# A change to a kernel

A Trainium2 kernel in Tile for eight cores. Each change is traced through the code before it is run; then its result is given, and at the end why.

## The inputs

From the reference program:

~~~python
kernel_name = 'mk_seq_preln_d1_jaxref_r8_008e20'
~~~

The reference program's inputs, by name, type and shape, before any split over the cores:

~~~text
L0_attn_x: bfloat16 [32, 256, 128]
L0_attn_W_in: bfloat16 [512, 128]
L0_attn_conv_w: bfloat16 [256, 1, 4]
L0_attn_conv_b: bfloat16 [256]
L0_attn_W_gate: bfloat16 [96, 256]
L0_attn_W_delta: bfloat16 [256, 64]
L0_attn_delta_bias: bfloat16 [256]
L0_attn_A_log: bfloat16 [256, 16]
L0_attn_D: bfloat16 [256]
L0_attn_W_out: bfloat16 [128, 256]
L0_ffn_gate_w: bfloat16 [8, 128]
L0_ffn_w_gate: bfloat16 [8, 128, 176]
L0_ffn_w_up: bfloat16 [8, 128, 176]
L0_ffn_w_down: bfloat16 [8, 176, 128]
L0_ffn_sw_gate: bfloat16 [128, 352]
L0_ffn_sw_up: bfloat16 [128, 352]
L0_ffn_sw_down: bfloat16 [352, 128]
~~~

## The kernel

This version passes the check below. Lines that stand in the diff are not repeated here, as marked.

~~~python
import numpy as np
import ml_dtypes
import concourse.bass as bass
from concourse import mybir
from concourse.kernels.custom_comms.mesh import tile_mesh_allgather_device
ALU = mybir.AluOpType
AF = mybir.ActivationFunctionType
BF = mybir.dt.bfloat16
F32 = mybir.dt.float32
AX = mybir.AxisListType.X
CORES = ("core_a", "core_b", "hbm")
GROUPS = [list(range(8))]
H2 = 2
NG = 2
S = 16
E = 8
FE = 176
NF = E * FE
NSH = 352
def input_shard_spec():
    return {"L0_attn_x": (CORES, None, None)}
def kernel(tc, ins, outs):
    nc = tc.nc
    out = outs[0][:, :, :]
    V, G, A, PE, SP = nc.vector, nc.gpsimd, nc.scalar, nc.tensor, nc.sync
    I = {k[3:]: v[(slice(None),) * len(v.shape)] for k, v in ins.items()}
    x_d = I["attn_x"]
    cst = np.zeros((128, 192), np.float32)
    cst[:, :128] = np.eye(128)
    cst[:, 128:] = np.tile(np.eye(64), (2, 1))
    cst_d = nc.inline_tensor(cst.astype(ml_dtypes.bfloat16), name="cst")
# ... lines 32 to 38 stand in the diff
        tc.tile_pool(name="psy", bufs=2, space=bass.MemoryType.PSUM) as py,
# ... lines 40 to 52 stand in the diff
        win = wp.tile([128, 4, 128], BF, name="win")
        A.dma_start(out=win[:], in_=I["attn_W_in"].rearrange("(a p) d -> p a d", p=128))
        cw = wp.tile([128, 2, 4], BF, name="cw")
        A.dma_start(out=cw[:], in_=I["attn_conv_w"].rearrange("(a p) o k -> p a (o k)", p=128))
        wg_ = wp.tile([96, 256], BF, name="wgate")
        SP.dma_start(out=wg_[:], in_=I["attn_W_gate"])
        wd_ = wp.tile([128, 2, 64], BF, name="wdelta")
        SP.dma_start(out=wd_[:], in_=I["attn_W_delta"].rearrange("(a p) r -> p a r", p=128))
        rows = wp.tile([1, 2, 256], BF, name="rows")
        SP.dma_start(out=rows[:, 0, :], in_=I["attn_conv_b"].unsqueeze(0))
        SP.dma_start(out=rows[:, 1, :], in_=I["attn_delta_bias"].unsqueeze(0))
        alog = wp.tile([128, 2, S], BF, name="alog")
# ... lines 65 to 135 stand in the diff
            e0 = (128 * j) // FE
            e1 = (128 * j + 127) // FE
            if e0 == e1:
                segs.append([(e0, None)])
            else:
# ... lines 141 to 201 stand in the diff
                    PE.matmul(pz[:], wz[:, a, m * 128:(m + 1) * 128], u[g][:, a], start=(a == 0), stop=False)
# ... lines 203 to 354 stand in the diff
~~~

## The check

Each version is built for the chip and then run in the instruction-level simulator with its race detector on. The run must end, and the outputs must be finite and agree with the reference within bounds. A version can fail by a data race, a semaphore race, a deadlock, NaN or inf, wrong values, a read of memory that it has not written, or a refusal by the build. The simulator fills memory that was never written with NaN and refuses most reads of bytes that still belong to an earlier tile. Tile gives a tile its slot at its first write; tiles of one tag take their slots in the order in which the code first writes them, while other ready work may be reordered; a deadlock over slots is found when the kernel is built. The race detector takes semaphore waits and drains, with what follows from them, as order. Queue order serves between TensorE's matmuls and transposes, except in the row-tile case below; on another engine it does not order a compute instruction's write after an earlier compute instruction's read, whatever the distance. It also counts as data races, when nothing orders them, two engines on one PSUM bank and 32-partition quadrant, reads included; two matmuls from different row tiles of one tiling mode into one bank and quadrant; and two Pool instructions in which different Q7 cores both read or both write the same 16 partitions, the cores being counted from each operand's start partition. A wait on an engine's compute instruction covers its earlier compute instructions. Most reads of SBUF or PSUM bytes last written under another tensor's name are refused, padding included.

## Change 1, to the kernel above

~~~diff
--- before.py
+++ after.py
@@ -32,7 +32,7 @@
     with (
         tc.tile_pool(name="w", bufs=1) as wp,
         tc.tile_pool(name="act", bufs=1) as ap,
-        tc.tile_pool(name="rot", bufs=4) as rp,
+        tc.tile_pool(name="rot", bufs=2) as rp,
         tc.tile_pool(name="dr", bufs=1, space=bass.MemoryType.DRAM) as dp,
         tc.tile_pool(name="psx", bufs=2, space=bass.MemoryType.PSUM) as px,
         tc.tile_pool(name="psm", bufs=4, space=bass.MemoryType.PSUM) as pm,
@@ -40,13 +40,12 @@
     ):
         def mm_bank(name, dt=F32, cols=512):
             return pm.tile([128, cols], dt, name=name, tag="mm")
-        xt = []
-        for g in range(NG):
-            t = wp.tile([128, 4, 128], BF, name=f"x{g}")
+        xt = [wp.tile([128, 4, 128], BF, name=f"x{g}") for g in range(NG)]
+        def load_x(g):
             for q in range(2):
-                SP.dma_start(out=t[64 * q:64 * q + 64],
-                             in_=x_d[2 * g + q].rearrange("(b p) d -> p b d", p=64))
-            xt.append(t)
+                SP.dma_start(out=xt[g][64 * q:64 * q + 64].rearrange("p b d -> p (b d)"),
+                             in_=x_d[2 * g + q].rearrange("(t b) d -> t (b d)", b=4))
+        load_x(0)
         cs = wp.tile([128, 192], BF, name="cs")
         A.dma_start(out=cs[:], in_=cst_d[:, :])
         ident = cs[:, :128]
@@ -65,71 +64,106 @@
         A.dma_start(out=alog[:], in_=I["attn_A_log"].rearrange("(a p) s -> p a s", p=128))
         dsk = wp.tile([128, 2], BF, name="dsk")
         A.dma_start(out=dsk[:], in_=I["attn_D"].rearrange("(a p) -> p a", p=128))
+        load_x(1)
         wo_ = wp.tile([128, 256], BF, name="wout")
         SP.dma_start(out=wo_[:], in_=I["attn_W_out"])
         gw_ = wp.tile([8, 128], BF, name="gw")
         SP.dma_start(out=gw_[:], in_=I["ffn_gate_w"])
-        wg = wp.tile([128, NF + NSH], BF, name="wg")
+        xr = []
+        for n in range(4):
+            t = wp.tile([128, 2, 128], BF, name=f"xr{n}")
+            SP.dma_start(out=t[:].rearrange("p c d -> p (c d)"), in_=x_d[n].rearrange("(t c) d -> t (c d)", c=2))
+            xr.append(t)
+        wg = wp.tile([128, 14 * 128], BF, name="wg")
+        wu = wp.tile([128, 14 * 128], BF, name="wu")
+        wdn = wp.tile([128, 14, 128], BF, name="wdn")
+        G.memset(wg[:, NF + NSH:], 0.0)
+        G.memset(wu[:, NF + NSH:], 0.0)
+        G.memset(wdn[96:, 13, :], 0.0)
         SP.dma_start(out=wg[:, :NF].rearrange("d (e f) -> d e f", e=E),
                      in_=I["ffn_w_gate"].rearrange("e d f -> d e f"))
-        SP.dma_start(out=wg[:, NF:], in_=I["ffn_sw_gate"])
-        wu = wp.tile([128, NF + NSH], BF, name="wu")
+        SP.dma_start(out=wg[:, NF:NF + NSH], in_=I["ffn_sw_gate"])
         SP.dma_start(out=wu[:, :NF].rearrange("d (e f) -> d e f", e=E),
                      in_=I["ffn_w_up"].rearrange("e d f -> d e f"))
-        SP.dma_start(out=wu[:, NF:], in_=I["ffn_sw_up"])
-        wdn = wp.tile([128, 14, 128], BF, name="wdn")
+        SP.dma_start(out=wu[:, NF:NF + NSH], in_=I["ffn_sw_up"])
         SP.dma_start(out=wdn[:, :11, :], in_=I["ffn_w_down"].rearrange("e f d -> (e f) d")
                      .rearrange("(j p) d -> p j d", p=128))
         SP.dma_start(out=wdn[:, 11:13, :], in_=I["ffn_sw_down"][:256].rearrange("(j p) d -> p j d", p=128))
         SP.dma_start(out=wdn[:96, 13, :], in_=I["ffn_sw_down"][256:])
+        xnT = [ap.tile([128, 2, 259], BF, name=f"xnT{g}") for g in range(NG)]
+        u = [ap.tile([128, 2, 512], BF, name=f"u{g}") for g in range(NG)]
+        so = [ap.tile([128, 2, 2, 256], BF, name=f"so{g}") for g in range(NG)]
+        dl = [ap.tile([128, 2, 512], BF, name=f"dl{g}") for g in range(NG)]
+        du = [ap.tile([128, 2, 512], BF, name=f"du{g}") for g in range(NG)]
+        duT = [ap.tile([128, 4, 2, 128], BF, name=f"duT{g}") for g in range(NG)]
+        dgb = [ap.tile([128, 4, S, 64], BF, name=f"dgb{g}") for g in range(NG)]
+        cbc = [ap.tile([128, 2, S, 256], BF, name=f"cbc{g}") for g in range(NG)]
+        yg = [ap.tile([128, 2, 256], BF, name=f"yg{n}") for n in range(4)]
+        for g in range(NG):
+            G.memset(xnT[g][:, :, 0:3], 0.0)
         ones = wp.tile([1, 512], BF, name="ones")
         V.memset(ones[:], 1.0)
         npow = wp.tile([128, 4], F32, name="npow")
         V.memset(npow[:], -0.5)
-        cwf = wp.tile([128, 2, 4], F32, name="cwf")
-        V.tensor_copy(out=cwf[:], in_=cw[:])
+        def nat(ap_):
+            return ap_.rearrange("p (b q t) -> p q b t", b=4, q=2)
+        def tim(ap_):
+            return ap_.rearrange("p q (t b) -> p q b t", b=4)
+        def ln_stats(src, nb):
+            st = rp.tile([128, nb, 6], F32, name="st")
+            mv = rp.tile([128, nb, 2], F32, name="mv")
+            for b in range(nb):
+                V.bn_stats(out=st[:, b, :], in_=src[:, b, :])
+            for b in range(nb):
+                V.bn_aggr(out=mv[:, b, :], in_=st[:, b, :])
+            ve = rp.tile([128, nb], F32, name="ve")
+            V.tensor_scalar(out=ve[:], in0=mv[:, :, 1], scalar1=1e-5, scalar2=None, op0=ALU.add)
+            rs = rp.tile([128, nb], F32, name="rs")
+            G.tensor_tensor(out=rs[:], in0=ve[:], in1=npow[:, :nb], op=ALU.pow)
+            return mv, rs
         wint = wp.tile([128, 4, 256], BF, name="wint")
-        for a in range(2):
-            ps = mm_bank("ps_wint")
-            dg = rp.tile([128, 4, 128], BF, name="dgk", bufs=2)
-            for k in range(4):
-                V.tensor_scalar(out=dg[:, k, :], in0=ident, scalar1=cwf[:, a, k:k + 1], scalar2=None, op0=ALU.mult)
-            PE.matmul(ps[:], win[:, a, :], dg[:].rearrange("p k h -> p (k h)"), start=True, stop=True)
-            A.copy(wint[:, :, a * 128:(a + 1) * 128], ps[:].rearrange("p (k h) -> p k h", k=4))
         wot = wp.tile([128, 2, 128], BF, name="wot")
-        pt = mm_bank("pt1", BF, 1024)
-        for a in range(2):
-            PE.transpose(pt[:, a * 128:(a + 1) * 128], win[:, 2 + a, :], ident)
-        for a in range(2):
-            PE.transpose(pt[:, 256 + a * 96:256 + a * 96 + 96], wg_[:, a * 128:(a + 1) * 128], ident[:96, :96])
-        for a in range(2):
-            PE.transpose(pt[:, 512 + a * 128:512 + (a + 1) * 128], wo_[:, a * 128:(a + 1) * 128], ident)
-        PE.transpose(pt[:, 768:776], gw_[:], ident[:8, :8])
-        A.copy(wot[:], pt[:, :256].rearrange("p (a h) -> p a h", a=2))
         wbc = wp.tile([128, 2, 32], BF, name="wbc")
-        A.copy(wbc[:], pt[:, 256:448].rearrange("p (a h) -> p a h", a=2)[:, :, 64:96])
+        wz = wp.tile([128, 2, 256], BF, name="wz")
+        nega = wp.tile([128, 2, S], F32, name="nega")
+        ddiag = wp.tile([128, 2, 128], BF, name="ddiag")
+        def prep_in():
+            cwf = wp.tile([128, 2, 4], F32, name="cwf")
+            V.tensor_copy(out=cwf[:], in_=cw[:])
+            for a in range(2):
+                ps = mm_bank("ps_wint")
+                dg = rp.tile([128, 4, 128], BF, name="dgk")
+                for k in range(4):
+                    V.tensor_scalar(out=dg[:, k, :], in0=ident, scalar1=cwf[:, a, k:k + 1], scalar2=None, op0=ALU.mult)
+                PE.matmul(ps[:], win[:, a, :], dg[:].rearrange("p k h -> p (k h)"), start=True, stop=True)
+                A.copy(wint[:, :, a * 128:(a + 1) * 128], ps[:].rearrange("p (k h) -> p k h", k=4))
+        def prep_gate():
+            pt2 = mm_bank("pt2", BF, 1024)
+            for a in range(2):
+                PE.transpose(pt2[:64, a * 128:(a + 1) * 128], wd_[:, a, :], ident)
+            for a in range(2):
+                PE.transpose(pt2[:, 256 + a * 96:256 + a * 96 + 96], wg_[:, a * 128:(a + 1) * 128], ident[:96, :96])
+            for a in range(2):
+                PE.transpose(pt2[:, 512 + a * 128:512 + (a + 1) * 128], win[:, 2 + a, :], ident)
+            wdt = wp.tile([64, 256], BF, name="wdt")
+            V.tensor_copy(out=wdt[:], in_=pt2[:64, :256])
+            V.tensor_copy(out=wbc[:], in_=pt2[:, 256:448].rearrange("p (a h) -> p a h", a=2)[:, :, 64:96])
+            V.tensor_copy(out=wot[:], in_=pt2[:, 512:768].rearrange("p (a h) -> p a h", a=2))
+            psd = mm_bank("psd")
+            for a in range(2):
+                PE.matmul(psd[:, a * 256:(a + 1) * 256], wg_[:64, a * 128:(a + 1) * 128], wdt[:], start=True, stop=True)
+            A.copy(wz[:], psd[:].rearrange("p (a h) -> p a h", a=2))
+            A.activation(nega[:], alog[:], AF.Exp)
+            V.tensor_scalar(out=nega[:], in0=nega[:], scalar1=-1.0, scalar2=None, op0=ALU.mult)
+        def prep_d():
+            dskf = wp.tile([128, 2], F32, name="dskf")
+            V.tensor_copy(out=dskf[:], in_=dsk[:])
+            for a in range(2):
+                V.tensor_scalar(out=ddiag[:, a, :], in0=ident, scalar1=dskf[:, a:a + 1], scalar2=None, op0=ALU.mult)
         wout = wp.tile([128, 2, 128], BF, name="woutT")
-        V.tensor_copy(out=wout[:], in_=pt[:, 512:768].rearrange("p (a h) -> p a h", a=2))
-        gwt = wp.tile([128, 8], BF, name="gwt")
-        V.tensor_copy(out=gwt[:], in_=pt[:, 768:776])
-        pt2 = mm_bank("pt2", BF, 1024)
-        for a in range(2):
-            PE.transpose(pt2[:64, a * 128:(a + 1) * 128], wd_[:, a, :], ident)
-        wdt = wp.tile([64, 256], BF, name="wdt")
-        V.tensor_copy(out=wdt[:], in_=pt2[:64, :256])
-        psd = mm_bank("psd")
-        for a in range(2):
-            PE.matmul(psd[:, a * 256:(a + 1) * 256], wg_[:64, a * 128:(a + 1) * 128], wdt[:], start=True, stop=True)
-        wz = wp.tile([128, 2, 256], BF, name="wz")
-        A.copy(wz[:], psd[:].rearrange("p (a h) -> p a h", a=2))
-        dskf = wp.tile([128, 2], F32, name="dskf")
-        V.tensor_copy(out=dskf[:], in_=dsk[:])
-        ddiag = wp.tile([128, 2, 128], BF, name="ddiag")
-        for a in range(2):
-            V.tensor_scalar(out=ddiag[:, a, :], in0=ident, scalar1=dskf[:, a:a + 1], scalar2=None, op0=ALU.mult)
-        nega = wp.tile([128, 2, S], F32, name="nega")
-        A.activation(nega[:], alog[:], AF.Exp)
-        V.tensor_scalar(out=nega[:], in0=nega[:], scalar1=-1.0, scalar2=None, op0=ALU.mult)
+        gwc = wp.tile([128, 2, 8], BF, name="gwc")
+        wog = wp.tile([128, 2, 2, 8], BF, name="wog")
+        xrT = wp.tile([128, 4, 2, 128], BF, name="xrT")
         segs = []
         nsplit = 0
         for j in range(11):
@@ -141,61 +175,76 @@
                 segs.append([(e0, nsplit), (e1, nsplit + 1)])
                 nsplit += 2
         wuz = wp.tile([128, nsplit, 128], BF, name="wuz")
-        G.memset(wuz[:], 0.0)
-        for j in range(11):
-            for e, z in segs[j]:
-                if z is not None:
-                    lo = max(128 * j, e * FE)
-                    hi = min(128 * j + 128, (e + 1) * FE)
-                    G.tensor_copy(out=wuz[:, z, lo - 128 * j:hi - 128 * j], in_=wu[:, lo:hi])
-        xnT = [ap.tile([128, 2, 259], BF, name=f"xnT{g}") for g in range(NG)]
-        for g in range(NG):
-            G.memset(xnT[g][:, :, 0:3], 0.0)
-        u = [ap.tile([128, 2, 512], BF, name=f"u{g}") for g in range(NG)]
-        so = [ap.tile([128, 2, 2, 256], BF, name=f"so{g}") for g in range(NG)]
-        dl = [ap.tile([128, 2, 512], BF, name=f"dl{g}") for g in range(NG)]
-        du = [ap.tile([128, 2, 512], BF, name=f"du{g}") for g in range(NG)]
-        duT = [ap.tile([128, 4, 2, 128], BF, name=f"duT{g}") for g in range(NG)]
-        dgb = [ap.tile([128, 4, S, 64], BF, name=f"dgb{g}") for g in range(NG)]
-        cbc = [ap.tile([128, 2, S, 256], BF, name=f"cbc{g}") for g in range(NG)]
-        yg = [ap.tile([128, 2, 512], BF, name=f"yg{g}") for g in range(NG)]
-        def qt(ap_):
-            return ap_.rearrange("p (b q t) -> p q b t", b=4, q=2)
-        def bqt(ap_):
-            return ap_.rearrange("p (q b t) -> p q b t", b=4, q=2)
-        def layernorm(src, dst):
-            st = rp.tile([128, 4, 6], F32, name="st", bufs=2)
-            mv = rp.tile([128, 4, 2], F32, name="mv", bufs=2)
+        def prep_late():
+            gs = wp.tile([8, 1], F32, name="gs")
+            V.tensor_reduce(out=gs[:], in_=gw_[:], axis=AX, op=ALU.add)
+            V.tensor_scalar(out=gs[:], in0=gs[:], scalar1=1.0 / 128, scalar2=None, op0=ALU.mult)
+            gf = wp.tile([8, 128], F32, name="gf")
+            V.tensor_scalar(out=gf[:], in0=gw_[:], scalar1=gs[:], scalar2=None, op0=ALU.subtract)
+            gh = wp.tile([8, 2, 128], BF, name="gh")
+            V.tensor_copy(out=gh[:, 0, :], in_=gf[:])
+            V.tensor_tensor(out=gh[:, 1, :], in0=gf[:], in1=gh[:, 0, :], op=ALU.subtract)
+            pt = mm_bank("pt1", BF, 1024)
+            for a in range(2):
+                PE.transpose(pt[:, a * 128:(a + 1) * 128], wo_[:, a * 128:(a + 1) * 128], ident)
+            for i in range(2):
+                PE.transpose(pt[:, 256 + 8 * i:264 + 8 * i], gh[:, i, :], ident[:8, :8])
+            V.tensor_copy(out=wout[:], in_=pt[:, :256].rearrange("p (a h) -> p a h", a=2))
+            V.tensor_copy(out=gwc[:], in_=pt[:, 256:272].rearrange("p (i e) -> p i e", i=2))
+            pw = mm_bank("pw")
+            for a in range(2):
+                for i in range(2):
+                    PE.matmul(pw[:, a * 8:a * 8 + 8], wo_[:, a * 128:(a + 1) * 128], gwc[:, i, :], start=(i == 0), stop=(i == 1))
+            for a in range(2):
+                V.tensor_copy(out=wog[:, a, 0, :], in_=pw[:, a * 8:a * 8 + 8])
+                V.tensor_tensor(out=wog[:, a, 1, :], in0=pw[:, a * 8:a * 8 + 8], in1=wog[:, a, 0, :], op=ALU.subtract)
+            px_ = mm_bank("pxr", BF, 1024)
+            for n in range(4):
+                for c in range(2):
+                    PE.transpose(px_[:, (2 * n + c) * 128:(2 * n + c + 1) * 128], xr[n][:, c, :], ident)
+            A.copy(xrT[:].rearrange("p n c t -> p (n c t)"), px_[:])
+            G.memset(wuz[:], 0.0)
+            for j in range(11):
+                for e, z in segs[j]:
+                    if z is not None:
+                        lo = max(128 * j, e * FE)
+                        hi = min(128 * j + 128, (e + 1) * FE)
+                        G.tensor_copy(out=wuz[:, z, lo - 128 * j:hi - 128 * j], in_=wu[:, lo:hi])
+        def stage_a(g, hook=None):
+            mv, rs = ln_stats(xt[g], 4)
+            xn = rp.tile([128, 4, 128], BF, name="xn")
             for b in range(4):
-                V.bn_stats(out=st[:, b, :], in_=src[:, b, :])
-            for b in range(4):
-                V.bn_aggr(out=mv[:, b, :], in_=st[:, b, :])
-            ve = rp.tile([128, 4], F32, name="ve", bufs=2)
-            V.tensor_scalar(out=ve[:], in0=mv[:, :, 1], scalar1=1e-5, scalar2=None, op0=ALU.add)
-            rs = rp.tile([128, 4], F32, name="rs", bufs=2)
-            G.tensor_tensor(out=rs[:], in0=ve[:], in1=npow[:], op=ALU.pow)
-            for b in range(4):
-                V.tensor_scalar(out=dst[:, b, :], in0=src[:, b, :], scalar1=mv[:, b, 0:1], scalar2=rs[:, b:b + 1],
+                V.tensor_scalar(out=xn[:, b, :], in0=xt[g][:, b, :], scalar1=mv[:, b, 0:1], scalar2=rs[:, b:b + 1],
                                 op0=ALU.subtract, op1=ALU.mult)
-        def stage_a(g):
-            xn = rp.tile([128, 4, 128], BF, name="xn", bufs=2)
-            layernorm(xt[g], xn)
             tp = mm_bank("tpx", BF, 1024)
             for b in range(4):
                 PE.transpose(tp[:, b * 128:(b + 1) * 128], xn[:, b, :], ident)
-            A.copy(xnT[g][:, :, 3:].rearrange("p q (b t) -> p b q t", b=4),
-                   tp[:, :512].rearrange("p (b q t) -> p b q t", b=4, q=2))
+            A.copy(tim(xnT[g][:, :, 3:]), nat(tp[:, :512]))
+            if hook:
+                hook()
             for a in range(2):
                 pu = mm_bank("pu")
                 for k in range(4):
                     PE.matmul(pu[:], wint[:, k, a * 128:(a + 1) * 128], xnT[g][:, :, k:k + 256],
                               start=(k == 0), stop=False)
                 PE.matmul(pu[:], rows[:, 0, a * 128:(a + 1) * 128], ones[:], start=False, stop=True)
-                A.activation(qt(u[g][:, a]), bqt(pu[:]), AF.Silu)
+                A.activation(nat(u[g][:, a]), tim(pu[:].rearrange("p (q t) -> p q t", q=2)), AF.Silu)
             for a in range(2):
                 po = mm_bank("po")
                 PE.matmul(po[:], wot[:, a, :], xnT[g][:, :, 3:], start=True, stop=True)
                 A.activation(so[g][:, a], po[:].rearrange("p (q t) -> p q t", q=2), AF.Silu)
+            pb = mm_bank("pb")
+            for b in range(4):
+                for a in range(2):
+                    PE.matmul(pb[:, b * S:(b + 1) * S], u[g][:, a, b * 128:(b + 1) * 128], wbc[:, a, :16],
+                              start=(a == 0), stop=(a == 1))
+            bT = rp.tile([128, 4, S], BF, name="bT")
+            V.tensor_copy(out=bT[:], in_=pb[:, :64].rearrange("p (b s) -> p b s", b=4))
+            for b in range(4):
+                for s0, s1, eng in ((0, 4, V), (4, 16, G)) if g == 0 else ((0, 16, G),):
+                    eng.tensor_tensor(out=dgb[g][:, b, s0:s1],
+                                      in0=cs[:, 128:].unsqueeze(1).broadcast_to([128, s1 - s0, 64]),
+                                      in1=bT[:, b, s0:s1].unsqueeze(2).broadcast_to([128, s1 - s0, 64]), op=ALU.mult)
             for m in range(2):
                 pz = mm_bank("pz")
                 for a in range(2):
@@ -203,152 +252,166 @@
                 PE.matmul(pz[:], rows[:, 1, m * 128:(m + 1) * 128], ones[:], start=False, stop=True)
                 A.activation(dl[g][:, m], pz[:], AF.Softplus)
                 V.tensor_tensor(out=du[g][:, m], in0=dl[g][:, m], in1=u[g][:, m], op=ALU.mult)
+            td = mm_bank("td", BF, 1024)
+            for a in range(2):
+                for b in range(4):
+                    PE.transpose(td[:, (a * 4 + b) * 128:(a * 4 + b + 1) * 128], du[g][:, a, b * 128:(b + 1) * 128], ident)
+                V.tensor_copy(out=duT[g][:, :, a, :], in_=td[:, a * 512:(a + 1) * 512].rearrange("p (b h) -> p b h", b=4))
             pc = mm_bank("pc")
             for a in range(2):
                 PE.matmul(pc[:S, :], wbc[:, a, 16:32], u[g][:, a], start=(a == 0), stop=(a == 1))
-            csb = rp.tile([S, 512], BF, name="csb", bufs=2)
-            A.copy(csb[:], pc[:S, :])
-            cdr = dp.tile([S, 512], BF, name=f"cdr{g}")
-            SP.dma_start(out=cdr[:], in_=csb[:])
+            csb = rp.tile([S, 2, 256], BF, name="csb")
+            A.copy(tim(csb[:]), nat(pc[:S, :]))
+            cdr = dp.tile([2, S, 256], BF, name=f"cdr{g}")
+            SP.dma_start(out=cdr[:, :, :].rearrange("q s t -> s q t"), in_=csb[:])
             for q in range(2):
-                SP.dma_start(out=cbc[g][:, q].rearrange("p s (b t) -> p s b t", b=4),
-                             in_=cdr[:, :].rearrange("s (b q t) -> q s b t", b=4, q=2)[q].unsqueeze(0).broadcast_to([128, S, 4, 64]))
-            pb = mm_bank("pb")
-            for b in range(4):
-                for a in range(2):
-                    PE.matmul(pb[:, b * S:(b + 1) * S], u[g][:, a, b * 128:(b + 1) * 128], wbc[:, a, :16],
-                              start=(a == 0), stop=(a == 1))
-            bT = rp.tile([128, 4, S], BF, name="bT", bufs=2)
-            V.tensor_copy(out=bT[:], in_=pb[:, :64].rearrange("p (b s) -> p b s", b=4))
-            V.tensor_tensor(out=dgb[g][:].rearrange("p b s t -> p (b s) t"),
-                            in0=cs[:, 128:].unsqueeze(1).broadcast_to([128, 64, 64]),
-                            in1=bT[:].rearrange("p b s -> p (b s)").unsqueeze(2).broadcast_to([128, 64, 64]),
-                            op=ALU.mult)
-            td = mm_bank("td", BF, 1024)
-            for b in range(4):
-                for a in range(2):
-                    PE.transpose(td[:, (b * 2 + a) * 128:(b * 2 + a + 1) * 128],
-                                 du[g][:, a, b * 128:(b + 1) * 128], ident)
-            A.copy(duT[g][:].rearrange("p b a h -> p (b a h)"), td[:])
-        def stage_b(g, a):
-            fs = []
+                SP.dma_start(out=cbc[g][:, q], in_=cdr[q].unsqueeze(0).broadcast_to([128, S, 256]))
+        fs = {}
+        def exps(g, a):
             for s4 in range(S // 4):
-                f = rp.tile([128, 2, 4, 256], BF, name="f", bufs=5)
-                fs.append(f)
+                f = rp.tile([128, 2, 4, 256], BF, name="f", bufs=12)
+                fs[g, a, s4] = f
                 for s in range(4):
-                    A.activation(f[:, :, s, :].rearrange("p q (b t) -> p q b t", b=4), qt(dl[g][:, a]), AF.Exp,
+                    A.activation(tim(f[:, :, s, :]), nat(dl[g][:, a]), AF.Exp,
                                  scale=nega[:, a, 4 * s4 + s:4 * s4 + s + 1])
                 G.memset(f[:, :, :, 0:1], 0.0)
-            yp = py.tile([128, 2, 256], F32, name="yp", tag="y")
+        def stage_b(g, q, a):
+            yp = py.tile([128, 256], F32, name="yp", tag="y")
             for sp in range(S // 2):
-                hs = rp.tile([128, 2, 2, 256], BF, name="hs", bufs=4)
-                ch = rp.tile([128, 2, 2, 256], BF, name="ch", bufs=6)
-                for q in range(2):
-                    xb = px.tile([128, 2, 256], F32, name="xb", tag="x")
-                    for b in range(4):
-                        PE.matmul(xb[:, :, b * 64:(b + 1) * 64], duT[g][64 * q:64 * q + 64, b, a, :],
-                                  dgb[g][64 * q:64 * q + 64, b, 2 * sp:2 * sp + 2, :], start=True, stop=True)
-                    sl = slice(2 * sp, 2 * sp + 2)
-                    V.tensor_tensor_scan(out=hs[:, q].rearrange("p s t -> p (s t)"),
-                                         data0=fs[sp // 2][:, q, 2 * (sp % 2):2 * (sp % 2) + 2].rearrange("p s t -> p (s t)"),
-                                         data1=xb[:].rearrange("p s t -> p (s t)"),
-                                         initial=0.0, op0=ALU.mult, op1=ALU.add)
-                    G.tensor_tensor(out=ch[:, q], in0=hs[:, q], in1=cbc[g][:, q, sl], op=ALU.mult)
-                for s in (2 * sp, 2 * sp + 1):
-                    PE.matmul(yp[:], ident, ch[:, :, s % 2, :], start=(s == 0), stop=False)
-            PE.matmul(yp[:], ddiag[:, a, :], qt(u[g][:, a]), start=False, stop=True)
-            V.tensor_tensor(out=qt(yg[g][:, a]), in0=yp[:].rearrange("p q (b t) -> p q b t", b=4),
-                            in1=so[g][:, a].rearrange("p q (b t) -> p q b t", b=4), op=ALU.mult)
-        def stage_c(g):
+                xb = px.tile([128, 2, 256], F32, name="xb", tag="x")
+                for b in range(4):
+                    PE.matmul(xb[:].rearrange("p s (t b) -> p s b t", b=4)[:, :, b, :], duT[g][64 * q:64 * q + 64, b, a, :],
+                              dgb[g][64 * q:64 * q + 64, b, 2 * sp:2 * sp + 2, :], start=True, stop=True)
+                hs = rp.tile([128, 2, 256], BF, name="hs", bufs=4)
+                ch = rp.tile([128, 2, 256], BF, name="ch", bufs=5)
+                V.tensor_tensor_scan(out=hs[:].rearrange("p s t -> p (s t)"),
+                                     data0=fs[g, a, sp // 2][:, q, 2 * (sp % 2):2 * (sp % 2) + 2].rearrange("p s t -> p (s t)"),
+                                     data1=xb[:].rearrange("p s t -> p (s t)"),
+                                     initial=0.0, op0=ALU.mult, op1=ALU.add)
+                G.tensor_tensor(out=ch[:], in0=hs[:], in1=cbc[g][:, q, 2 * sp:2 * sp + 2], op=ALU.mult)
+                for s in range(2):
+                    PE.matmul(yp[:], ident, ch[:, s, :], start=(sp == 0 and s == 0), stop=False)
+            PE.matmul(yp[:].rearrange("p (t b) -> p b t", b=4), ddiag[:, a, :], nat(u[g][:, a])[:, q], start=False, stop=True)
+            V.tensor_tensor(out=yg[2 * g + q][:, a], in0=yp[:], in1=so[g][:, a, q], op=ALU.mult)
+        def stage_c(n, fast):
+            ygc = yg[n][:].rearrange("p a (t c) -> p a c t", c=2)
             p1 = mm_bank("p1")
-            for b in range(4):
+            for c in range(2):
                 for a in range(2):
-                    PE.matmul(p1[:, b * 128:(b + 1) * 128], yg[g][:, a, b * 128:(b + 1) * 128], wout[:, a, :],
-                              start=(a == 0), stop=False)
-                PE.matmul(p1[:, b * 128:(b + 1) * 128], ident, xt[g][:, b, :], start=False, stop=True)
-            x1 = rp.tile([128, 4, 128], F32, name="x1", bufs=2)
-            A.copy(x1[:], p1[:].rearrange("p (b d) -> p b d", b=4))
-            xn = rp.tile([128, 4, 128], BF, name="xn2", bufs=2)
-            layernorm(x1, xn)
+                    PE.matmul(p1[:, c * 128:(c + 1) * 128], ygc[:, a, c, :], wout[:, a, :], start=(a == 0), stop=False)
+                PE.matmul(p1[:, c * 128:(c + 1) * 128], ident, xr[n][:, c, :], start=False, stop=True)
+            pl = mm_bank("pl")
+            for c in range(2):
+                k = 0
+                for i in range(2):
+                    for a in range(2):
+                        PE.matmul(pl[:, c * 8:c * 8 + 8], ygc[:, a, c, :], wog[:, a, i, :], start=(k == 0), stop=False)
+                        k += 1
+                    PE.matmul(pl[:, c * 8:c * 8 + 8], xrT[:, n, c, :], gwc[:, i, :], start=False, stop=(i == 1))
+            x1 = rp.tile([128, 2, 128], F32, name="x1")
+            A.copy(x1[:], p1[:, :256].rearrange("p (b d) -> p b d", b=2))
+            mv, rs = ln_stats(x1, 2)
+            xn = rp.tile([128, 2, 128], BF, name="xn2")
+            for b in range(2):
+                V.tensor_scalar(out=xn[:, b, :], in0=x1[:, b, :], scalar1=mv[:, b, 0:1], scalar2=rs[:, b:b + 1],
+                                op0=ALU.subtract, op1=ALU.mult)
             tp = mm_bank("tp2", BF, 1024)
-            for b in range(4):
+            for b in range(2):
                 PE.transpose(tp[:, b * 128:(b + 1) * 128], xn[:, b, :], ident)
-            xT = rp.tile([128, 512], BF, name="xT", bufs=2)
-            A.copy(xT[:], tp[:, :512])
-            pl = mm_bank("pl")
-            for b in range(4):
-                PE.matmul(pl[:, b * 8:(b + 1) * 8], xT[:, b * 128:(b + 1) * 128], gwt[:], start=True, stop=True)
-            lg = rp.tile([128, 4, 8], F32, name="lg", bufs=2)
-            V.tensor_copy(out=lg[:], in_=pl[:, :32].rearrange("p (b e) -> p b e", b=4))
-            mx = rp.tile([128, 4, 8], F32, name="mx", bufs=2)
-            for b in range(4):
+            xT = rp.tile([128, 256], BF, name="xT")
+            A.copy(xT[:], tp[:, :256])
+            lg = rp.tile([128, 2, 8], F32, name="lg")
+            V.tensor_tensor(out=lg[:], in0=pl[:, :16].rearrange("p (b e) -> p b e", b=2),
+                            in1=rs[:].unsqueeze(2).broadcast_to([128, 2, 8]), op=ALU.mult)
+            mx = rp.tile([128, 2, 8], F32, name="mx")
+            for b in range(2):
                 V.max(out=mx[:, b, :], in_=lg[:, b, :])
-            ls = rp.tile([128, 4, 8], F32, name="ls", bufs=2)
-            V.tensor_tensor(out=ls[:], in0=lg[:], in1=mx[:, :, 0:1].broadcast_to([128, 4, 8]), op=ALU.subtract)
-            ex = rp.tile([128, 4, 8], F32, name="ex", bufs=2)
+            ls = rp.tile([128, 2, 8], F32, name="ls")
+            V.tensor_tensor(out=ls[:], in0=lg[:], in1=mx[:, :, 0:1].broadcast_to([128, 2, 8]), op=ALU.subtract)
+            ex = rp.tile([128, 2, 8], F32, name="ex")
             A.activation(ex[:], ls[:], AF.Exp)
-            mk = rp.tile([128, 4, 8], F32, name="mk", bufs=2)
-            V.tensor_tensor(out=mk[:], in0=lg[:], in1=mx[:, :, 1:2].broadcast_to([128, 4, 8]), op=ALU.is_ge)
-            em = rp.tile([128, 4, 8], F32, name="em", bufs=2)
+            mk = rp.tile([128, 2, 8], F32, name="mk")
+            V.tensor_tensor(out=mk[:], in0=lg[:], in1=mx[:, :, 1:2].broadcast_to([128, 2, 8]), op=ALU.is_ge)
+            em = rp.tile([128, 2, 8], F32, name="em")
             V.tensor_tensor(out=em[:], in0=mk[:], in1=ex[:], op=ALU.mult)
-            zz = rp.tile([128, 2, 4], F32, name="zz", bufs=2)
+            zz = rp.tile([128, 2, 2], F32, name="zz")
             V.tensor_reduce(out=zz[:, 0, :], in_=ex[:], axis=AX, op=ALU.add)
             V.tensor_reduce(out=zz[:, 1, :], in_=em[:], axis=AX, op=ALU.add)
-            den = rp.tile([128, 4], F32, name="den", bufs=2)
+            den = rp.tile([128, 2], F32, name="den")
             V.scalar_tensor_tensor(out=den[:], in0=zz[:, 0, :], scalar=1e-20, in1=zz[:, 1, :], op0=ALU.mult, op1=ALU.add)
-            rd = rp.tile([128, 4], F32, name="rd", bufs=2)
+            rd = rp.tile([128, 2], F32, name="rd")
             V.reciprocal(out=rd[:], in_=den[:])
-            cm = rp.tile([128, 4, 8], BF, name="cm", bufs=2)
-            V.scalar_tensor_tensor(out=cm[:], in0=em[:], scalar=2.5, in1=rd[:].unsqueeze(2).broadcast_to([128, 4, 8]),
+            cm = rp.tile([128, 2, 8], BF, name="cm")
+            V.scalar_tensor_tensor(out=cm[:], in0=em[:], scalar=2.5, in1=rd[:].unsqueeze(2).broadcast_to([128, 2, 8]),
                                    op0=ALU.mult, op1=ALU.mult)
-            tc_ = mm_bank("tcm", BF, 1024)
-            for b in range(4):
-                PE.transpose(tc_[:8, b * 128:(b + 1) * 128], cm[:, b, :], ident)
-            cmT = rp.tile([8, 512], BF, name="cmT", bufs=2)
-            V.tensor_copy(out=cmT[:], in_=tc_[:8, :512])
-            cmd = dp.tile([8, 512], BF, name=f"cmd{g}")
-            SP.dma_start(out=cmd[:], in_=cmT[:])
-            cmb = rp.tile([128, 8, 512], BF, name="cmb", bufs=1)
-            SP.dma_start(out=cmb[:], in_=cmd[:, :].unsqueeze(0).broadcast_to([128, 8, 512]))
-            xc = rp.tile([128, 8, 512], BF, name="xc", bufs=1)
-            for e in range(E):
-                V.tensor_tensor(out=xc[:, e, :], in0=xT[:], in1=cmb[:, e, :], op=ALU.mult)
-            hT = rp.tile([128, 14, 512], BF, name="hT", bufs=1)
-            for j in (11, 12, 13, 0, 1, 2, 3, 4, 5, 6, 7, 8, 9, 10):
-                m = 96 if j == 13 else 128
+            xc = rp.tile([128, 8, 256], BF, name="xc", bufs=1)
+            if fast:
+                for e in range(0, E, 2):
+                    pcb = mm_bank("pcb")
+                    for i in range(2):
+                        for c in range(2):
+                            PE.matmul(pcb[:, (2 * i + c) * 128:(2 * i + c + 1) * 128],
+                                      cm[:, c, e + i:e + i + 1].broadcast_to([128, 128]), ident, start=True, stop=True)
+                    V.tensor_tensor(out=xc[:, e:e + 2, :], in0=xT[:].unsqueeze(1).broadcast_to([128, 2, 256]),
+                                    in1=pcb[:].rearrange("p (e t) -> p e t", e=2), op=ALU.mult)
+            else:
+                tcm = mm_bank("tcm", BF, 1024)
+                for c in range(2):
+                    PE.transpose(tcm[:8, c * 128:(c + 1) * 128], cm[:, c, :], ident)
+                cmT = rp.tile([8, 256], BF, name="cmT")
+                V.tensor_copy(out=cmT[:], in_=tcm[:8, :256])
+                cmd = dp.tile([8, 256], BF, name=f"cmd{n}")
+                SP.dma_start(out=cmd[:], in_=cmT[:])
+                cmb = rp.tile([128, 8, 256], BF, name="cmb", bufs=1)
+                SP.dma_start(out=cmb[:], in_=cmd[:, :].unsqueeze(0).broadcast_to([128, 8, 256]))
+                V.tensor_tensor(out=xc[:], in0=xT[:].unsqueeze(1).broadcast_to([128, 8, 256]), in1=cmb[:], op=ALU.mult)
+            hT = rp.tile([128, 14, 256], BF, name="hT")
+            for jp in (6, 0, 1, 2, 3, 4, 5):
                 pg = mm_bank("pg")
-                PE.matmul(pg[:m], wg[:, j * 128:j * 128 + m], xT[:], start=True, stop=True)
-                sg = rp.tile([128, 512], BF, name="sg")
-                A.activation(sg[:m], pg[:m], AF.Silu)
                 pu = mm_bank("pup")
-                if j >= 11:
-                    PE.matmul(pu[:m], wu[:, j * 128:j * 128 + m], xT[:], start=True, stop=True)
-                else:
-                    for i, (e, z) in enumerate(segs[j]):
-                        w = wu[:, j * 128:(j + 1) * 128] if z is None else wuz[:, z, :]
-                        PE.matmul(pu[:], w, xc[:, e, :], start=(i == 0), stop=(i == len(segs[j]) - 1))
-                V.tensor_tensor(out=hT[:m, j, :], in0=sg[:m], in1=pu[:m], op=ALU.mult)
-            pd = py.tile([128, 4, 128], F32, name="pd", tag="y")
-            for b in range(4):
+                for i in range(2):
+                    j = 2 * jp + i
+                    PE.matmul(pg[:, i * 256:(i + 1) * 256], wg[:, j * 128:(j + 1) * 128], xT[:], start=True, stop=True)
+                sg = rp.tile([128, 512], BF, name="sg", bufs=4)
+                A.activation(sg[:], pg[:], AF.Silu)
+                for i in range(2):
+                    j = 2 * jp + i
+                    o = pu[:, i * 256:(i + 1) * 256]
+                    if j >= 11:
+                        PE.matmul(o, wu[:, j * 128:(j + 1) * 128], xT[:], start=True, stop=True)
+                    else:
+                        for z_, (e, z) in enumerate(segs[j]):
+                            w = wu[:, j * 128:(j + 1) * 128] if z is None else wuz[:, z, :]
+                            PE.matmul(o, w, xc[:, e, :], start=(z_ == 0), stop=(z_ == len(segs[j]) - 1))
+                V.tensor_tensor(out=hT[:, 2 * jp:2 * jp + 2, :].rearrange("p j t -> p (j t)"), in0=sg[:], in1=pu[:], op=ALU.mult)
+            pd = py.tile([128, 2, 128], F32, name="pd", tag="y")
+            for c in range(2):
                 for j in range(14):
-                    m = 96 if j == 13 else 128
-                    PE.matmul(pd[:, b, :], hT[:m, j, b * 128:(b + 1) * 128], wdn[:m, j, :], start=(j == 0), stop=(j == 13))
-            res = rp.tile([128, 4, 128], BF, name="res", bufs=2)
+                    PE.matmul(pd[:, c, :], hT[:, j, c * 128:(c + 1) * 128], wdn[:, j, :], start=(j == 0), stop=(j == 13))
+            res = rp.tile([128, 2, 128], BF, name="res")
             V.tensor_tensor(out=res[:], in0=pd[:], in1=x1[:], op=ALU.add)
-            every = rp.tile([128, 8, 512], BF, name="every", bufs=1)
-            tile_mesh_allgather_device(tc, every[:], res[:].rearrange("p b d -> p (b d)"), "R p f -> S p R f",
+            every = rp.tile([128, 8, 256], BF, name="every", bufs=1)
+            tile_mesh_allgather_device(tc, every[:], res[:].rearrange("p c d -> p (c d)"), "R p f -> S p R f",
                                        replica_groups=GROUPS)
-            o4 = out.rearrange("(r n) (b t) d -> n t r b d", n=4, b=4)
-            for q in range(2):
-                for r2 in range(2):
-                    eng = SP if r2 == 0 else A
-                    for r in range(4 * r2, 4 * r2 + 4):
-                        eng.dma_start(out=o4[2 * g + q, :, r], in_=every[64 * q:64 * q + 64, r, :].rearrange("t (b d) -> t b d", b=4))
-        stage_a(0)
+            SP.dma_start(out=out.rearrange("(r n) (t c) d -> n t r (c d)", n=4, c=2)[n], in_=every[:])
+        prep_in()
+        stage_a(0, hook=prep_gate)
+        exps(0, 0)
+        prep_d()
+        stage_b(0, 0, 0)
+        exps(0, 1)
+        prep_late()
         stage_a(1)
-        stage_b(0, 0)
-        stage_b(0, 1)
-        stage_c(0)
-        stage_b(1, 0)
-        stage_b(1, 1)
-        stage_c(1)
+        stage_b(0, 0, 1)
+        stage_c(0, False)
+        exps(1, 0)
+        stage_b(0, 1, 0)
+        stage_b(0, 1, 1)
+        stage_c(1, False)
+        exps(1, 1)
+        stage_b(1, 0, 0)
+        stage_b(1, 0, 1)
+        stage_c(2, False)
+        stage_b(1, 1, 0)
+        stage_b(1, 1, 1)
+        stage_c(3, True)
~~~

### Trace

1. Hunks in order.
- Pools: `rot` default bufs goes 4 to 2.
- `x` loads: token = 4t+b on partition 64q+t, both in `x0`, `x1`.
- Weights: `xr0..3` added. `wg`, `wu` widened to 1792 columns. Three Pool memsets pad `wg`, `wu` and `wdn[96:, 13, :]`.
- Preparation becomes `prep_in`, `prep_gate`, `prep_d`, `prep_late`, with new `gwc`, `wog`, `xrT`.
- `stage_a`: time order (t b), `dgb` split over V and G, `td` evacuated in halves, `cdr` reshaped.
- `exps` is split off with `f` bufs=12. `stage_b` runs per (g, q, a), `stage_c` per n, with `pcb` when fast.
- The gather width becomes 256, with one output DMA per n.

2. Token order. `xt[g][64*q+t, b]` holds token 4t+b, so `tp` column b·128+64q+t is read by `nat` as (q, b, t). `tim(xnT[g][:, :, 3:])` writes it at 3+4t+b. `xnT` is then in time order, and `k:k+256` with k=0..3 reads a causal window whose first three columns are memset to zero. `u`, `dl` and `du` are in nat order; `so`, `f`, `csb` and `cbc` are in time order. For q=1, t=63, b=3, the nat column is 3·128+64+63=511 and the time column is 255. Both views agree.

3. `stage_b`. Matmul b writes `xb` columns 4t+b, 64 per s. Each start flag clears bits but not data, so the other three b's survive. K rows 64q..64q+63 form one row tile for all four. Could a later q=1 tile meet a q=0 tile in the same bank? The slot is reused only after the scan, `data1=xb`, has read it, and that scan waited for the earlier matmuls. This is ordered. `f[:, :, :, 0:1]` set to zero resets the scan at each s. The last `yp` matmul maps u's (b, t) onto 4t+b; the product with `so[g][:, a, q]` matches in order.

4. Slots. `f`: exps(0,0), (0,1) and (1,0) fill 12. exps(1,1) needs the four of (0,0), last read in `stage_b(0, 1, 0)`, which stands earlier in the code. `mm` has four banks; `stage_c` holds `p1` and `pl`, then `tp2`, and `p1` is freed by the copy to `x1`. `pl` waits only for `rs`, which comes from `x1`. Later `pg` and `pu` need two. `py` alternates between `yp` and `pd`, each consumed before the second next one. No cycle of slots appears.

5. Space, in bytes per partition with 32-byte rounding.
- `w`: x 2048, cs 384, win 1024, cw 32, wgate 512, wdelta 256, rows 1024, alog 64, dsk 32, wout 512, gw 256, xr 2048, wg+wu+wdn 10752, ones 1024, npow 32, wint 2048, wot 512, wbc 128, wz 1024, nega 128, ddiag 512, cwf 32, wdt 512, dskf 32, woutT 512, gwc 32, wog 64, xrT 2048, wuz (14 pieces) 3584, gs 32, gf 512, gh 512. Sum 32224.
- `act`: xnT 2112, five pairs of 4096 = 20480, dgb 16384, cbc 32768, yg 4096. Sum 75840.
- `rot`: f 49152, hT 14336, ch 5120, hs 4096, sg 4096, xc 4096, cmb 4096, every 4096, dgk 2048, xn 2048, csb 2048, x1 2048, xn2 1024, xT 1024, cmT 1024, res 1024, bT 256, statistics 384, small gate tiles 1024. Sum 103040.
- Total 211104, against about 212,800 (about 208 KiB). It fits by about 1,700 bytes as far as printed lines show; whether the gather helper takes SBUF is not printed.

6. Gate algebra. `gf` is gw minus its row mean, so rs·(x1·gf) equals LN(x1)·gw. `wog` sums over both halves of `gwc` and is itself split into two halves; `xrT` adds the residual. Each `pl` group for c starts at k=0 and ends before the next c starts. `lg` reads one PSUM operand, `pl`, and `rs` from SBUF. This is legal and consistent.

7. Padding. `hT` for j=13 is silu(0)·0 in rows 96..127, given zeroed `wg`, `wu` columns 1760..1791; `wdn[96:, 13]` is zeroed, and its DMAs cover the rest. Is anything read unwritten? No: 1408+352=1760, and the memsets cover the last 32 columns.

8. PSUM halves. `td` is one bank: V copies half a=0 before PE writes a=1. The pair is on one tensor and one bank, so Tile serialises it.

9. Fast path. The stationary `cm` column is broadcast with step 0 and multiplied by `ident`, giving cm[n] on every partition. The Trainium skill's page on TensorE puts column steps from -1023 to 1024 within fast weight load, which includes 0. `xc` is in order (c, t), as is `xT`.

10. Gather and output. `every` is [128, 8, 256], and the output view for n is [128, 8, 256] with token 2t+c, matching `xr`. The helper's synchronisation is not printed; it was already called twice on one buffer.

11. Pool neighbours. The added lines are `G.memset(wg[:, NF + NSH:], 0.0)`, `G.memset(wu[:, NF + NSH:], 0.0)` and `G.memset(wdn[96:, 13, :], 0.0)`, then `G.memset(xnT[g][:, :, 0:3], 0.0)`. By the check, cores count from the operand's start partition: the `wdn` memset has core 0 on 96..111 and core 1 on 112..127. The `wu` memset starts at 0, so cores 6 and 7 write those partitions. Different cores thus both write the same 16 partitions. Does anything order them? They touch different tiles, so no data dependency exists, and none reads a prior result. The Trainium skill's GPSIMD page states that consecutive Pool instructions are no barrier between the Q7 cores, and tells the author to put a wait on the producer's completion semaphore between them. No printed line supplies one. The other printed Pool operands start at partition 0, so this is the one odd access. The bytes are disjoint, but the check names partitions, reads included, rather than bytes.

12. Weighing. Layout, gate algebra, slots and space hold. The tight margin of about 1,700 bytes is a lesser risk. The Pool memset from partition 96 beside full-height Pool memsets matches the race rule in its words, on any schedule that inserts no wait between them. The remaining doubt is whether Tile adds an order for this pair. The forecast is a data race between Pool instructions at the `wdn` padding.

Verdict before the run: it fails with a data race (chance of passing: 42 in 100).

### Result

The version passed the check.

## Why change 1 passed

A near version read memory that it had not written, or went out of bounds:

~~~text
concourse.bass_interp.WorkerFailure: Worker process crashed during simulation: 1 (exit code 1), 2 (exit code 1), 3 (exit code 1), 4 (exit code 1), 5 (exit code 1), 6 (exit code 1), 7 (exit code 1), 8 (exit code 1)
Worker 1 raised RuntimeError: Attempt to read data for sbuf tensor ddiag_193 (id: 52) accessed memory that's uninitialized
(The other workers' errors are in this exception's `raised`, and on stderr.)
~~~

From that version to this one:

~~~diff
--- before.py
+++ after.py
@@ -156,4 +156,9 @@
             A.activation(nega[:], alog[:], AF.Exp)
             V.tensor_scalar(out=nega[:], in0=nega[:], scalar1=-1.0, scalar2=None, op0=ALU.mult)
+        def prep_d():
+            dskf = wp.tile([128, 2], F32, name="dskf")
+            V.tensor_copy(out=dskf[:], in_=dsk[:])
+            for a in range(2):
+                V.tensor_scalar(out=ddiag[:, a, :], in0=ident, scalar1=dskf[:, a:a + 1], scalar2=None, op0=ALU.mult)
         wout = wp.tile([128, 2, 128], BF, name="woutT")
         gwc = wp.tile([128, 2, 8], BF, name="gwc")
@@ -172,8 +177,4 @@
         wuz = wp.tile([128, nsplit, 128], BF, name="wuz")
         def prep_late():
-            dskf = wp.tile([128, 2], F32, name="dskf")
-            V.tensor_copy(out=dskf[:], in_=dsk[:])
-            for a in range(2):
-                V.tensor_scalar(out=ddiag[:, a, :], in0=ident, scalar1=dskf[:, a:a + 1], scalar2=None, op0=ALU.mult)
             gs = wp.tile([8, 1], F32, name="gs")
             V.tensor_reduce(out=gs[:], in_=gw_[:], axis=AX, op=ALU.add)
@@ -397,4 +398,5 @@
         stage_a(0, hook=prep_gate)
         exps(0, 0)
+        prep_d()
         stage_b(0, 0, 0)
         exps(0, 1)
~~~

The risk lies in moving preparation into functions: each weight must be written before the first call that reads it. `stage_b` ends its `yp` group with `ddiag[:, a, :]` as the stationary operand, so the call `stage_b(0, 0, 0)` already needs `ddiag`. In this version `prep_d()` stands between `exps(0, 0)` and `stage_b(0, 0, 0)`; it copies `dsk` to `dskf` and writes both halves of `ddiag`.

In the near version those writes stood in `prep_late`, which is called only after `stage_b(0, 0, 0)` and `exps(0, 1)`. The read therefore came first in the code, with no earlier write to wait for. The message names `ddiag_193` as uninitialized; it does not name the reader, but that matmul is the only read of `ddiag` in the code.

The deciding rule comes from the check: a version can fail by a read of memory that it has not written, as by this matmul's read of `ddiag`. Tile draws its dependencies from the traced accesses, so a write issued later cannot supply an earlier read. The remaining outputs of `prep_late` (`wout`, `gwc`, `wog`, `xrT`, `wuz`) are first read outside it by `stage_c(0, False)`, after it; `wot`, `wbc`, `wz` and `nega` come from the hook `prep_gate`, before their uses.

On a chip. No chip run of this version is shown, and a pass in the simulator leaves that open.

The trace in hindsight. Step 11 went wrong. It took `G.memset(wdn[96:, 13, :], 0.0)` beside `G.memset(wu[:, NF + NSH:], 0.0)` for a race because different Q7 cores write partitions 96 to 127. Its count of the cores follows the check's words, which name partitions and not bytes; what does not stand is the step from there, taken in step 12, to a reported race. The GPSIMD page's hazard is one core using data that another core wrote; here no byte is shared, and the `wdn` loads cover only `wdn[:96, 13, :]` and columns 0 to 12. The run reported no race; whether a wait stood between the two memsets or something else cleared the pair is not shown.

No step checked the call list at the end for writes before reads; step 4 used it for slots. Step 3 followed the closing `yp` matmul for its column order but never asked who writes `ddiag`, and step 7 asked about unwritten memory only for padding. Listing each name written in `prep_in`, `prep_gate`, `prep_d` and `prep_late` against its first reading call would have shown the tight spot and the line that closes it. The byte sums of step 5 recount correctly. Step 4 is loose in saying that `py` alternates between `yp` and `pd`: two `yp` tiles come before each `pd`, though its conclusion stands.

To carry over. When setup code is split into functions called between pipeline stages, list every tile each function writes and check that its call precedes the first call that reads it. For two Pool writes from different start partitions, look for a wait between them; this pass does not show that disjoint bytes suffice.
